# DLRM tower kernel: two more tables on the one-hot path, one-hot building split between VectorE and ScalarE, and buffers, PSUM banks and step order rearranged

A Trainium2 kernel in raw Bass, reviewed for correctness before it was run.

## The reference

~~~python
import numpy as np
import jax
import jax.numpy as jnp
def _softmax(x, axis=-1):
    return jax.nn.softmax(x, axis=axis)
def _gelu(x):
    return jax.nn.gelu(x, approximate=True)
def _silu(x):
    return jax.nn.silu(x)
def _sigmoid(x):
    return jax.nn.sigmoid(x)
def _layernorm(x, axis=-1, eps=1e-05):
    m = jnp.mean(x, axis=axis, keepdims=True)
    v = jnp.var(x, axis=axis, keepdims=True)
    return (x - m) / jnp.sqrt(v + eps)
def _scatter_add(tgt, idx, src, axis=0):
    return tgt.at[idx].add(src)
def _segment_sum(src, seg, n):
    return jax.ops.segment_sum(src, seg, n)
kernel_name = 'mk_dlrm_tower_d1_rec_r8_602d09'
def setup_inputs(seed: int=0):
    np.random.seed(seed)
    _w = jnp.asarray
    def _rec_inputs():
        import jax
        import jax.numpy as jnp
        _tk = jax.random.key(seed)
        dense_ctx = jax.random.normal(jax.random.fold_in(_tk, 190), (512, 16), jnp.float32)
        ids = jnp.stack([jax.random.randint(jax.random.fold_in(_tk, 200 + f), (512,), 0, v, jnp.int32) for f, v in enumerate([125000, 1000, 12500, 12500, 1250, 12500, 12500, 12500, 1250, 12500, 12500, 12500, 1000, 1000, 1250, 1000, 12500, 1000, 1250, 1000, 1000, 1000, 1000, 1000, 1000, 1000, 1000])], axis=1)
        tbl_0 = 0.05 * jax.random.normal(jax.random.fold_in(_tk, 500 + 0), (125000, 128), jnp.float32)
        tbl_1 = 0.05 * jax.random.normal(jax.random.fold_in(_tk, 500 + 1), (1000, 128), jnp.float32)
        tbl_2 = 0.05 * jax.random.normal(jax.random.fold_in(_tk, 500 + 2), (12500, 128), jnp.float32)
        tbl_3 = 0.05 * jax.random.normal(jax.random.fold_in(_tk, 500 + 3), (12500, 128), jnp.float32)
        tbl_4 = 0.05 * jax.random.normal(jax.random.fold_in(_tk, 500 + 4), (1250, 128), jnp.float32)
        tbl_5 = 0.05 * jax.random.normal(jax.random.fold_in(_tk, 500 + 5), (12500, 128), jnp.float32)
        tbl_6 = 0.05 * jax.random.normal(jax.random.fold_in(_tk, 500 + 6), (12500, 128), jnp.float32)
        tbl_7 = 0.05 * jax.random.normal(jax.random.fold_in(_tk, 500 + 7), (12500, 128), jnp.float32)
        tbl_8 = 0.05 * jax.random.normal(jax.random.fold_in(_tk, 500 + 8), (1250, 128), jnp.float32)
        tbl_9 = 0.05 * jax.random.normal(jax.random.fold_in(_tk, 500 + 9), (12500, 128), jnp.float32)
        tbl_10 = 0.05 * jax.random.normal(jax.random.fold_in(_tk, 500 + 10), (12500, 128), jnp.float32)
        tbl_11 = 0.05 * jax.random.normal(jax.random.fold_in(_tk, 500 + 11), (12500, 128), jnp.float32)
        tbl_12 = 0.05 * jax.random.normal(jax.random.fold_in(_tk, 500 + 12), (1000, 128), jnp.float32)
        tbl_13 = 0.05 * jax.random.normal(jax.random.fold_in(_tk, 500 + 13), (1000, 128), jnp.float32)
        tbl_14 = 0.05 * jax.random.normal(jax.random.fold_in(_tk, 500 + 14), (1250, 128), jnp.float32)
        tbl_15 = 0.05 * jax.random.normal(jax.random.fold_in(_tk, 500 + 15), (1000, 128), jnp.float32)
        tbl_16 = 0.05 * jax.random.normal(jax.random.fold_in(_tk, 500 + 16), (12500, 128), jnp.float32)
        tbl_17 = 0.05 * jax.random.normal(jax.random.fold_in(_tk, 500 + 17), (1000, 128), jnp.float32)
        tbl_18 = 0.05 * jax.random.normal(jax.random.fold_in(_tk, 500 + 18), (1250, 128), jnp.float32)
        tbl_19 = 0.05 * jax.random.normal(jax.random.fold_in(_tk, 500 + 19), (1000, 128), jnp.float32)
        tbl_20 = 0.05 * jax.random.normal(jax.random.fold_in(_tk, 500 + 20), (1000, 128), jnp.float32)
        tbl_21 = 0.05 * jax.random.normal(jax.random.fold_in(_tk, 500 + 21), (1000, 128), jnp.float32)
        tbl_22 = 0.05 * jax.random.normal(jax.random.fold_in(_tk, 500 + 22), (1000, 128), jnp.float32)
        tbl_23 = 0.05 * jax.random.normal(jax.random.fold_in(_tk, 500 + 23), (1000, 128), jnp.float32)
        tbl_24 = 0.05 * jax.random.normal(jax.random.fold_in(_tk, 500 + 24), (1000, 128), jnp.float32)
        tbl_25 = 0.05 * jax.random.normal(jax.random.fold_in(_tk, 500 + 25), (1000, 128), jnp.float32)
        tbl_26 = 0.05 * jax.random.normal(jax.random.fold_in(_tk, 500 + 26), (1000, 128), jnp.float32)
        _rk = jax.random.fold_in(_tk, 7)
        W_top1 = 0.0521996 * jax.random.normal(jax.random.fold_in(_tk, 801), (367, 512), jnp.float32)
        W_top2 = 0.0441942 * jax.random.normal(jax.random.fold_in(_tk, 802), (512, 256), jnp.float32)
        W_top3 = 0.0625 * jax.random.normal(jax.random.fold_in(_tk, 803), (256, 1), jnp.float32)
        b_top1 = jnp.zeros((512,), jnp.float32)
        b_top2 = jnp.zeros((256,), jnp.float32)
        return (dense_ctx, ids, tbl_0, tbl_1, tbl_2, tbl_3, tbl_4, tbl_5, tbl_6, tbl_7, tbl_8, tbl_9, tbl_10, tbl_11, tbl_12, tbl_13, tbl_14, tbl_15, tbl_16, tbl_17, tbl_18, tbl_19, tbl_20, tbl_21, tbl_22, tbl_23, tbl_24, tbl_25, tbl_26, W_top1, b_top1, W_top2, b_top2, W_top3)
    dense_ctx, ids, tbl_0, tbl_1, tbl_2, tbl_3, tbl_4, tbl_5, tbl_6, tbl_7, tbl_8, tbl_9, tbl_10, tbl_11, tbl_12, tbl_13, tbl_14, tbl_15, tbl_16, tbl_17, tbl_18, tbl_19, tbl_20, tbl_21, tbl_22, tbl_23, tbl_24, tbl_25, tbl_26, W_top1, b_top1, W_top2, b_top2, W_top3 = _rec_inputs()
    def _L0_rec_setup():
        import jax, jax.numpy as jnp
        import numpy as np
        def _tri_indices(num_feas):
            return np.array([i * num_feas + j for j in range(1, num_feas) for i in range(j)], dtype=np.int32)
        key = jax.random.key(seed)
        batch, num_feas, embed_dim = (2048, 27, 128)
        inputs = jax.random.normal(key, (batch, num_feas, embed_dim), dtype=jnp.float32)
        return {'inputs': inputs, 'num_feas': num_feas}
    _L0_rec_all = _L0_rec_setup()
    _L0_rec_in = {k: v for k, v in _L0_rec_all.items() if k in ()}
    del _L0_rec_all
    return {'dense_ctx': dense_ctx, 'ids': ids, 'tbl_0': tbl_0, 'tbl_1': tbl_1, 'tbl_2': tbl_2, 'tbl_3': tbl_3, 'tbl_4': tbl_4, 'tbl_5': tbl_5, 'tbl_6': tbl_6, 'tbl_7': tbl_7, 'tbl_8': tbl_8, 'tbl_9': tbl_9, 'tbl_10': tbl_10, 'tbl_11': tbl_11, 'tbl_12': tbl_12, 'tbl_13': tbl_13, 'tbl_14': tbl_14, 'tbl_15': tbl_15, 'tbl_16': tbl_16, 'tbl_17': tbl_17, 'tbl_18': tbl_18, 'tbl_19': tbl_19, 'tbl_20': tbl_20, 'tbl_21': tbl_21, 'tbl_22': tbl_22, 'tbl_23': tbl_23, 'tbl_24': tbl_24, 'tbl_25': tbl_25, 'tbl_26': tbl_26, 'W_top1': W_top1, 'b_top1': b_top1, 'W_top2': W_top2, 'b_top2': b_top2, 'W_top3': W_top3}
def reference(dense_ctx, ids, tbl_0, tbl_1, tbl_2, tbl_3, tbl_4, tbl_5, tbl_6, tbl_7, tbl_8, tbl_9, tbl_10, tbl_11, tbl_12, tbl_13, tbl_14, tbl_15, tbl_16, tbl_17, tbl_18, tbl_19, tbl_20, tbl_21, tbl_22, tbl_23, tbl_24, tbl_25, tbl_26, W_top1, b_top1, W_top2, b_top2, W_top3):
    import jax
    import jax.numpy as jnp
    def _L0_rec_ref(inputs, num_feas):
        import jax, jax.numpy as jnp
        import numpy as np
        def _tri_indices(num_feas):
            return np.array([i * num_feas + j for j in range(1, num_feas) for i in range(j)], dtype=np.int32)
        dot = jnp.einsum('bnd,bmd->bnm', inputs, inputs)
        idx = jnp.asarray(_tri_indices(num_feas))
        flat = dot.reshape(inputs.shape[0], num_feas * num_feas)
        return flat[:, idx]
    e = jnp.stack([tbl_0[ids[:, 0]], tbl_1[ids[:, 1]], tbl_2[ids[:, 2]], tbl_3[ids[:, 3]], tbl_4[ids[:, 4]], tbl_5[ids[:, 5]], tbl_6[ids[:, 6]], tbl_7[ids[:, 7]], tbl_8[ids[:, 8]], tbl_9[ids[:, 9]], tbl_10[ids[:, 10]], tbl_11[ids[:, 11]], tbl_12[ids[:, 12]], tbl_13[ids[:, 13]], tbl_14[ids[:, 14]], tbl_15[ids[:, 15]], tbl_16[ids[:, 16]], tbl_17[ids[:, 17]], tbl_18[ids[:, 18]], tbl_19[ids[:, 19]], tbl_20[ids[:, 20]], tbl_21[ids[:, 21]], tbl_22[ids[:, 22]], tbl_23[ids[:, 23]], tbl_24[ids[:, 24]], tbl_25[ids[:, 25]], tbl_26[ids[:, 26]]], axis=1)
    z = _L0_rec_ref(e, 27)
    z = z.reshape(z.shape[0], -1)
    h = jnp.concatenate([z, dense_ctx], axis=1)
    h = jnp.maximum(h @ W_top1 + b_top1, 0.0)
    h = jnp.maximum(h @ W_top2 + b_top2, 0.0)
    y = h @ W_top3
    return y
_drawn_inputs = setup_inputs
def setup_inputs(seed=0):
    import zlib
    import numpy as np
    out = dict(_drawn_inputs(seed))
    spreads = {'b_top1': (0.0, 0.1), 'b_top2': (0.0, 0.1)}
    factors = {}
    for name, (base, spread) in spreads.items():
        noise = np.random.default_rng([zlib.crc32(name.encode()), seed]).standard_normal(out[name].shape)
        drawn = base * np.exp(spread * noise) if base else spread * noise
        out[name] = jnp.asarray(drawn.astype(out[name].dtype))
    for name, factor in factors.items():
        out[name] = (out[name] * factor).astype(out[name].dtype)
    return out
~~~

## The kernel before

This version passed the check below.

~~~python
from contextlib import ExitStack
import numpy as np
import concourse.bass as bass
from concourse import mybir
P = 128
T = 4
B = T * P
F = 27
RING = F - 1
HALF = RING // 2
COLS = HALF + 1
DENSE = 16
H1, H2 = 512, 256
N1, N2 = H1 // P, H2 // P
KT = 4
LAST_K = 96
HOT = 11
CH = 8
PAIR = 2
ONEHOTS = 6
RAWS = 3
SPLITS = 4
PER = 4
GB = 16
WARM = 4
V = [125000, 1000, 12500, 12500, 1250, 12500, 12500, 12500, 1250, 12500, 12500, 12500, 1000,
     1000, 1250, 1000, 12500, 1000, 1250, 1000, 1000, 1000, 1000, 1000, 1000, 1000, 1000]
ROWS = 1000
HOT_F = [f for f in range(F) if V[f] == ROWS][:HOT]
GAT_F = [f for f in range(F) if f not in HOT_F]
ORDER = GAT_F + HOT_F
NG = len(GAT_F)
GG = [list(range(a, min(a + PER, NG))) for a in range(0, NG, PER)]
PAIRS = [list(range(a, min(a + PAIR, HOT))) for a in range(0, HOT, PAIR)]
F32 = mybir.dt.float32
F32R = mybir.dt.float32r
I32 = mybir.dt.int32
I16 = mybir.dt.int16
U32 = mybir.dt.uint32
ALU = mybir.AluOpType
ACT = mybir.ActivationFunctionType
STEPS = """
    hot 0 0, turn 0 0, hot 0 1, turn 0 1, hot 1 0, turn 0 2, hot 1 1, turn 0 3, hot 2 0, turn 1 0, turn 1 1,
    hot 2 1, turn 1 2, hot 3 0, turn 1 3, hot 3 1, turn 2 0, hot 4 0, turn 2 1, turn 2 2, hot 4 1, turn 2 3,
    hot 5 0, hot 5 1, dots 0 0, dots 0 1, turn 3 0, dots 1 0, dots 1 1, turn 3 1, l1 0, turn 3 2, dots 2 0, dots 2 1,
    l2 0, l1 1, l3 0, turn 3 3, l2 1, dots 3 0, dots 3 1, l3 1, l1 2, l2 2, l3 2, l1 3, l2 3, l3 3"""
STEPS = [(x.split()[0], *map(int, x.split()[1:])) for x in STEPS.split(",")]
TURNS = [x[1:] for x in STEPS if x[0] == "turn"]
def build(nc, ids, ids_hot, hot_rows, tables, dense, w1, w2, wb, consts, take_c, out):
    with ExitStack() as ctx:
        def sb(name, shape, dt=F32):
            return ctx.enter_context(nc.sbuf_tensor(name, shape, dt))
        def sem(name):
            return ctx.enter_context(nc.semaphore(name))
        ids_sb = sb("ids_sb", [P, T * F], I32)
        csb = sb("csb", [P, P + CH])
        mask = sb("mask", [P, HALF], I32)
        warm = sb("warm", [P, 512])
        idsb = sb("idsb", [P, HOT, B], I16)
        raw = sb("raw", [P, RAWS, CH * P])
        hi = sb("hi", [P, SPLITS, CH * P], F32R)
        lo = sb("lo", [P, SPLITS, CH * P], F32R)
        onehot = sb("onehot", [P, ONEHOTS, PAIR * B], F32R)
        E = sb("E", [P, T, NG, P])
        eT = sb("eT", [P, B, F])
        G = sb("G", [P, KT, B])
        w1_sb = sb("w1_sb", [P, KT, H1])
        w2_sb = sb("w2_sb", [P, N1, H2])
        wb_sb = sb("wb_sb", [P, 2 * N2])
        h1 = sb("h1", [P, 2, H1])
        h2 = sb("h2", [P, 2, H2])
        y = sb("y", [P, T])
        ident = csb[:, 0:P]
        ps = ctx.enter_context(nc.psum_tensor("ps", [P, 8, 512], F32))
        TURN, DOTS, L1, L2 = 2, 4, 0, 1
        ids_in, const_in, dense_in, w_in = sem("ids_in"), sem("const_in"), sem("dense_in"), sem("w_in")
        idsb_in = [sem(f"idsb_in{b}") for b in range(len(PAIRS))]
        raw_in = [sem(f"raw_in{k}") for k in range(HOT)]
        gathered = {(t, g): sem(f"gathered{t}_{g}") for t in range(T) for g in range(len(GG))}
        warm_set, G_zero = sem("warm_set"), sem("G_zero")
        hi_done, lo_done, idsp_done = sem("hi_done"), sem("lo_done"), sem("idsp_done")
        onehot_done, onehot_used = sem("onehot_done"), sem("onehot_used")
        hot_out = sem("hot_out")
        turn_done, turn_out = sem("turn_done"), sem("turn_out")
        dots_done, base_out, dots_out = sem("dots_done"), sem("base_out"), sem("dots_out")
        l1_done, l1_out = sem("l1_done"), sem("l1_out")
        l2_done, l2_out = sem("l2_done"), sem("l2_out")
        l3_done, l3_out, stored = sem("l3_done"), sem("l3_out"), sem("stored")
        block = ctx.enter_context(nc.Block())
        def hot_bank(b, j):
            return j
        def ids_bank(b):
            return 4 + 2 * (b % 2)
        def dots_bank(t):
            return DOTS + 2 * (t % 2)
        def spread(t, s, first, n):
            b0 = dots_bank(t)
            src = ps[32 * s:32 * s + F, b0:b0 + 2, 0:GB * F].rearrange("p b (g j) -> p j b g", j=F)
            return src[:, first:first + 4 * (n - 1) + 1:4, :, :]
        def place(t, s, m, n):
            c0 = t * P + 32 * s
            return G[32 * m:32 * m + F, 0:n, c0:c0 + 32].rearrange("p k (b g) -> p k b g", b=2)
        @block.sync
        def _(sp):
            sp.dma_start(ids_sb[:, :], ids).then_inc(ids_in, 16)
            sp.dma_start(raw[:, 0, :], hot_rows[:, 0, :]).then_inc(raw_in[0], 16)
            sp.dma_start(idsb[:, 0:PAIR, :], ids_hot[:, 0:PAIR, :].to_broadcast([P, PAIR, B])).then_inc(idsb_in[0], 16)
            sp.dma_start(raw[:, 1, :], hot_rows[:, 1, :]).then_inc(raw_in[1], 16)
            for b in range(1, len(PAIRS)):
                k0, k1 = PAIRS[b][0], PAIRS[b][-1] + 1
                sp.dma_start(idsb[:, k0:k1, :],
                             ids_hot[:, k0:k1, :].to_broadcast([P, k1 - k0, B])).then_inc(idsb_in[b], 16)
                for k in PAIRS[b]:
                    if k >= RAWS:
                        sp.wait_ge(lo_done, k - RAWS + 1)
                    sp.dma_start(raw[:, k % RAWS, :], hot_rows[:, k, :]).then_inc(raw_in[k], 16)
                if b == 2:
                    sp.wait_ge(G_zero, 1)
                    sp.dma_start(G[64:64 + DENSE + 1, KT - 1, :], dense).then_inc(dense_in, 16)
                    sp.dma_start(w1_sb[:, :, :], w1).then_inc(w_in, 16)
                    sp.dma_start(w2_sb[:, :, :], w2.rearrange("(k p) n -> p k n", p=P)).then_inc(w_in, 16)
                    sp.dma_start(wb_sb[:, :], wb).then_inc(w_in, 16)
                    sp.dma_start(mask[:, :], take_c).then_inc(w_in, 16)
            sp.wait_ge(l3_out, T)
            sp.dma_start(out.rearrange("(p t) f -> p (t f)", t=T), y[:, :]).then_inc(stored, 16)
            sp.wait_ge(stored, 16)
        @block.gpsimd
        def _(pool):
            pool.memset(warm[:, :], 0.0).then_inc(warm_set, 1)
            pool.wait_ge(ids_in, 16)
            for t in range(T):
                for g, slots in enumerate(GG):
                    for slot in slots:
                        f = ORDER[slot]
                        pool.indirect_dma_start(
                            out=E[:, t, slot, :], out_offset=None, in_=tables[f],
                            in_offset=bass.IndirectOffsetOnAxis(
                                ap=ids_sb[:, t * F + f:t * F + f + 1].bitcast(U32), axis=0),
                        ).then_inc(gathered[t, g], 16)
        @block.tensor
        def _(pe):
            def hot(b, half):
                if half == 0 and b:
                    pe.wait_ge(hot_out, PAIR * b)
                for c in range(half * CH // 2, (half + 1) * CH // 2):
                    u = CH * b + c
                    pe.wait_ge(onehot_done, u + 1)
                    for j, k in enumerate(PAIRS[b]):
                        if c == 0:
                            pe.wait_ge(lo_done, k + 1)
                        rows = slice(c * P, (c + 1) * P)
                        cols = onehot[:, u % ONEHOTS, j * B:(j + 1) * B]
                        acc = ps[:, hot_bank(b, j), :]
                        pe.matmul(acc, hi[:, k % SPLITS, rows], cols, start=(c == 0), stop=False)
                        mm = pe.matmul(acc, lo[:, k % SPLITS, rows], cols, start=False, stop=(c == CH - 1))
                    mm.then_inc(onehot_used, 1)
            def turn(t, g):
                i = TURNS.index((t, g))
                pe.wait_ge(gathered[t, g], 16 * len(GG[g]))
                if i >= 2:
                    pe.wait_ge(turn_out, i - 1)
                for q, slot in enumerate(GG[g]):
                    mm = pe.transpose(ps[:, TURN + i % 2, q * P:(q + 1) * P], E[:, t, slot, :], ident)
                mm.then_inc(turn_done, 1)
            def dots(t, half):
                if half == 0:
                    pe.wait_ge(turn_out, TURNS.index((t, len(GG) - 1)) + 1)
                    if t == 0:
                        pe.wait_ge(hot_out, HOT)
                    if t >= 2:
                        pe.wait_ge(dots_out, 4 * (t - 1))
                for g in range(GB):
                    for s in range(4):
                        c = t * P + 32 * s + GB * half + g
                        mm = pe.matmul(ps[32 * s:32 * s + F, dots_bank(t) + half, g * F:(g + 1) * F],
                                       eT[:, c, :], eT[:, c, :], start=True, stop=True)
                mm.then_inc(dots_done, 1)
            def layer1(t):
                if t == 0:
                    pe.wait_ge(w_in, 64)
                    pe.wait_ge(dense_in, 16)
                else:
                    pe.wait_ge(l1_out, t)
                pe.wait_ge(dots_out, 4 * (t + 1))
                for n in range(N1):
                    for k in range(KT):
                        rows = LAST_K if k == KT - 1 else P
                        mm = pe.matmul(ps[:, L1, n * P:(n + 1) * P], w1_sb[0:rows, k, n * P:(n + 1) * P],
                                       G[0:rows, k, t * P:(t + 1) * P], start=(n == 0 and k == 0),
                                       stop=(k == KT - 1), skip_group_check=True)
                mm.then_inc(l1_done, 1)
            def layer2(t):
                if t:
                    pe.wait_ge(l3_out, t)
                pe.wait_ge(l1_out, t + 1)
                for n in range(N2):
                    for k in range(N1):
                        mm = pe.matmul(ps[:, L2, n * P:(n + 1) * P], w2_sb[:, k, n * P:(n + 1) * P],
                                       h1[:, t % 2, k * P:(k + 1) * P], start=(n == 0 and k == 0),
                                       stop=(k == N1 - 1), skip_group_check=True)
                mm.then_inc(l2_done, 1)
            def layer3(t):
                pe.wait_ge(l2_out, t + 1)
                for k in range(N2):
                    mm = pe.matmul(ps[:, L2, H2:H2 + 1], h2[:, t % 2, k * P:(k + 1) * P],
                                   wb_sb[:, N2 + k:N2 + k + 1], start=(k == 0), stop=(k == N2 - 1))
                mm.then_inc(l3_done, 1)
            pe.wait_ge(warm_set, 1)
            for _ in range(WARM):
                pe.matmul(ps[:, 3, :], warm[:, 0:P], warm[:, :], start=True, stop=True)
            pe.wait_ge(const_in, 16)
            for kind, *x in STEPS:
                if kind == "hot":
                    hot(*x)
                elif kind == "turn":
                    turn(*x)
                elif kind == "dots":
                    dots(*x)
                elif kind == "l1":
                    layer1(*x)
                elif kind == "l2":
                    layer2(*x)
                else:
                    layer3(*x)
        @block.vector
        def _(dve):
            def low(k):
                dve.wait_ge(hi_done, k + 1)
                dve.tensor_tensor(lo[:, k % SPLITS, :], raw[:, k % RAWS, :],
                                  hi[:, k % SPLITS, :].bitcast(F32), ALU.subtract).then_inc(lo_done, 1)
            def columns(b, c):
                u, n = CH * b + c, len(PAIRS[b]) * B
                if c == 0:
                    dve.wait_ge(idsp_done, b + 1)
                if u >= ONEHOTS:
                    dve.wait_ge(onehot_used, u - ONEHOTS + 1)
                k0 = PAIRS[b][0]
                dve.tensor_scalar(onehot[:, u % ONEHOTS, 0:n],
                                  ps[:, ids_bank(b):ids_bank(b) + len(PAIRS[b]), :].rearrange("p k s -> p (k s)"),
                                  csb[:, P + c:P + c + 1], None, ALU.is_equal).then_inc(onehot_done, 1)
            dve.wait_ge(const_in, 16)
            for b in range(len(PAIRS)):
                for c in range(CH):
                    columns(b, c)
                    if b == 0 and c < len(PAIRS[0]):
                        low(PAIRS[0][c])
                    if b == 0 and c == 3:
                        dve.memset(G[:, :, :], 0.0).then_inc(G_zero, 1)
                    if b + 1 < len(PAIRS) and c in (4, 6) and (c - 4) // 2 < len(PAIRS[b + 1]):
                        low(PAIRS[b + 1][(c - 4) // 2])
            dve.wait_ge(w_in, 64)
            for t in range(T):
                for s in range(4):
                    dve.wait_ge(base_out, 4 * t + s + 1)
                    for m in range(4):
                        n = 4 if m == 0 else 3
                        op = dve.copy_predicated(
                            place(t, s, m, n),
                            mask[32 * m:32 * m + F, m:m + 4 * (n - 1) + 1:4].unsqueeze(2).unsqueeze(3)
                            .to_broadcast([F, n, 2, GB]), spread(t, s, m, n))
                    op.then_inc(dots_out, 1)
        @block.scalar
        def _(act):
            act.dma_start(csb[:, :], consts).then_inc(const_in, 16)
            def indices(b):
                act.wait_ge(idsb_in[b], 16)
                if b >= 2:
                    act.wait_ge(onehot_done, CH * (b - 1))
                k0, n = PAIRS[b][0], len(PAIRS[b])
                act.copy(ps[:, ids_bank(b):ids_bank(b) + n, :], idsb[:, k0:k0 + n, :]).then_inc(idsp_done, 1)
            def high(k):
                act.wait_ge(raw_in[k], 16)
                if k >= SPLITS:
                    act.wait_ge(onehot_used, CH * ((k - SPLITS) // PAIR + 1))
                act.copy(hi[:, k % SPLITS, :], raw[:, k % RAWS, :]).then_inc(hi_done, 1)
            high(0)
            indices(0)
            high(1)
            indices(1)
            high(2)
            high(3)
            for kind, a, b in ((*x, 0, 0)[:3] for x in STEPS):
                if kind == "hot" and b == 1:
                    if a + 2 < len(PAIRS):
                        indices(a + 2)
                    act.wait_ge(onehot_used, CH * (a + 1))
                    for j, k in enumerate(PAIRS[a]):
                        act.copy(eT[:, :, NG + k], ps[:, hot_bank(a, j), :]).then_inc(hot_out, 1)
                    for k in range(SPLITS + PAIR * a, min(SPLITS + PAIR * (a + 1), HOT)):
                        high(k)
                elif kind == "turn":
                    s0, ns = GG[b][0], len(GG[b])
                    i = TURNS.index((a, b))
                    act.wait_ge(turn_done, i + 1)
                    act.copy(eT[:, a * P:(a + 1) * P, s0:s0 + ns],
                             ps[:, TURN + i % 2, 0:ns * P].rearrange("p (f b) -> p b f", f=ns)).then_inc(turn_out, 1)
                elif kind == "dots" and b == 1:
                    act.wait_ge(dots_done, 2 * (a + 1))
                    for s in range(4):
                        for m in range(4):
                            n = 4 if m < 2 else 3
                            op = act.copy(place(a, s, m, n), spread(a, s, HALF + m, n))
                        op.then_inc(base_out, 1)
                elif kind == "l1":
                    act.wait_ge(l1_done, a + 1)
                    act.activation(h1[:, a % 2, :], ps[:, L1, :], ACT.Relu).then_inc(l1_out, 1)
                elif kind == "l2":
                    act.wait_ge(l2_done, a + 1)
                    for n in range(N2):
                        op = act.activation(h2[:, a % 2, n * P:(n + 1) * P], ps[:, L2, n * P:(n + 1) * P],
                                            ACT.Relu, bias=wb_sb[:, n:n + 1])
                    op.then_inc(l2_out, 1)
                elif kind == "l3":
                    act.wait_ge(l3_done, a + 1)
                    act.copy(y[:, a:a + 1], ps[:, L2, H2:H2 + 1]).then_inc(l3_out, 1)
def column_mask():
    mask = np.zeros((4, 32, HALF), np.int32)
    for k in range(HALF):
        mask[:, k + 1:k + HALF + 1, k] = 1
    return mask.reshape(P, HALF)
def first_layer_rows():
    rows = np.full((32, COLS), -1)
    for k in range(HALF):
        for i in range(RING):
            if i != k:
                j = k if k + 1 <= i <= k + HALF else k + HALF
                a, b = sorted((ORDER[i], ORDER[j]))
                rows[i, k] = b * (b - 1) // 2 + a
    for i in range(RING):
        a, b = sorted((ORDER[i], ORDER[RING]))
        rows[i, HALF] = b * (b - 1) // 2 + a
    assert sorted(rows[rows >= 0]) == list(range(F * (F - 1) // 2))
    return rows
def kernel(**inputs):
    import concourse.bacc as bacc
    from concourse.bass_utils import run_bass_kernel_spmd
    W1 = np.asarray(inputs["W_top1"])
    rows = first_layer_rows()
    w1 = np.zeros((4, 32, KT, H1), W1.dtype)
    for k in range(COLS):
        used = rows[:, k] >= 0
        w1[k % 4, used.nonzero()[0], k // 4] = W1[rows[used, k]]
    w1[2, 0:DENSE, KT - 1] = W1[F * (F - 1) // 2:]
    w1[2, DENSE, KT - 1] = np.asarray(inputs["b_top1"])
    ids = np.asarray(inputs["ids"])
    consts = np.concatenate([np.eye(P), CH * np.arange(P)[:, None] + np.arange(CH)], 1).astype(np.float32)
    hot_rows = np.zeros((HOT, P, CH * P), np.float32)
    for k, f in enumerate(HOT_F):
        hot_rows[k, 0:ROWS // CH] = np.asarray(inputs[f"tbl_{f}"]).reshape(ROWS // CH, CH * P)
    dense = np.ones((DENSE + 1, B), np.float32)
    dense[0:DENSE] = np.asarray(inputs["dense_ctx"]).reshape(P, T, DENSE).transpose(2, 1, 0).reshape(DENSE, B)
    arrays = {
        "ids": ids.reshape(P, T * F),
        "ids_hot": ids.reshape(P, T, F)[:, :, HOT_F].transpose(2, 1, 0).reshape(1, HOT, B).astype(np.int16),
        "hot_rows": hot_rows.transpose(1, 0, 2),
        "dense": dense,
        "w1": w1.reshape(P, KT, H1),
        "w2": inputs["W_top2"],
        "wb": np.concatenate([np.asarray(inputs["b_top2"]).reshape(N2, P).T,
                              np.asarray(inputs["W_top3"]).reshape(N2, P).T], 1),
        "consts": consts,
        "mask": column_mask(),
    }
    for f in GAT_F:
        arrays[f"tbl_{f}"] = inputs[f"tbl_{f}"]
    nc = bacc.Bacc("TRN2", target_bir_lowering=False, num_devices=1)
    aps = {}
    for name in arrays:
        a = arrays[name] = np.ascontiguousarray(arrays[name])
        aps[name] = nc.dram_tensor(f"in_{name}", a.shape, mybir.dt.from_np(a.dtype), kind="ExternalInput").ap()
    out = nc.dram_tensor("out", (B, 1), F32, kind="ExternalOutput").ap()
    build(nc, aps["ids"], aps["ids_hot"], aps["hot_rows"], {f: aps[f"tbl_{f}"] for f in GAT_F}, aps["dense"],
          aps["w1"], aps["w2"], aps["wb"], aps["consts"], aps["mask"], out)
    r = run_bass_kernel_spmd(nc, [{f"in_{n}": a for n, a in arrays.items()}], core_ids=[0])
    return r.results[0]["out"]
~~~

## The change

All thirteen 1000-row tables now go through the one-hot matmul, which leaves fourteen tables for indirect gathers. ScalarE takes one of the eight one-hot chunks of each pair (two in the last pair), computing Relu(1 - |id - row|) to relieve VectorE. One-hot slots are handed back in batches, and the broadcast ids sit in a three-slot ring. The activations `h1` and `h2` reuse `raw`, and the interaction dots rotate over three PSUM bank pairs so that they interleave with the MLP layers.

~~~diff
--- before.py
+++ after.py
@@ -13,9 +13,9 @@
 H1, H2 = 512, 256
 N1, N2 = H1 // P, H2 // P
 KT = 4
 LAST_K = 96
-HOT = 11
+HOT = 13
 CH = 8
 PAIR = 2
 ONEHOTS = 6
 RAWS = 3
@@ -31,20 +31,29 @@
 ORDER = GAT_F + HOT_F
 NG = len(GAT_F)
 GG = [list(range(a, min(a + PER, NG))) for a in range(0, NG, PER)]
 PAIRS = [list(range(a, min(a + PAIR, HOT))) for a in range(0, HOT, PAIR)]
+IDS = 3
+BY_ACT = [2 if b == len(PAIRS) - 1 else 1 for b in range(len(PAIRS))]
+BY_DVE = [CH - n for n in BY_ACT]
+FIRST = [sum(BY_DVE[:b]) for b in range(len(PAIRS) + 1)]
+GIVES = [[1, 3, n - 1] for n in BY_DVE]
+def gives_until(u):
+    b = max(x for x in range(len(PAIRS)) if FIRST[x] <= u)
+    return sum(map(len, GIVES[:b])) + sum(c < u - FIRST[b] for c in GIVES[b]) + 1
 F32 = mybir.dt.float32
 F32R = mybir.dt.float32r
 I32 = mybir.dt.int32
 I16 = mybir.dt.int16
 U32 = mybir.dt.uint32
 ALU = mybir.AluOpType
 ACT = mybir.ActivationFunctionType
 STEPS = """
-    hot 0 0, turn 0 0, hot 0 1, turn 0 1, hot 1 0, turn 0 2, hot 1 1, turn 0 3, hot 2 0, turn 1 0, turn 1 1,
-    hot 2 1, turn 1 2, hot 3 0, turn 1 3, hot 3 1, turn 2 0, hot 4 0, turn 2 1, turn 2 2, hot 4 1, turn 2 3,
-    hot 5 0, hot 5 1, dots 0 0, dots 0 1, turn 3 0, dots 1 0, dots 1 1, turn 3 1, l1 0, turn 3 2, dots 2 0, dots 2 1,
-    l2 0, l1 1, l3 0, turn 3 3, l2 1, dots 3 0, dots 3 1, l3 1, l1 2, l2 2, l3 2, l1 3, l2 3, l3 3"""
+    hot 0 0, turn 0 0, hot 0 1, turn 0 1, hot 1 0, turn 0 2, turn 0 3, hot 1 1, turn 1 0, hot 2 0, turn 1 1,
+    hot 2 1, turn 1 2, turn 1 3, hot 3 0, turn 2 0, hot 3 1, turn 2 1, hot 4 0, turn 2 2, turn 2 3, hot 4 1,
+    hot 5 0, turn 3 0, turn 3 1, hot 5 1, hot 6 0, turn 3 2, hot 6 1, turn 3 3,
+    dots 0 0, dots 0 1, dots 1 0, l1 0, dots 1 1, l2 0, dots 2 0, l1 1, dots 2 1, l3 0, dots 3 0, l2 1, dots 3 1,
+     l1 2, l3 1, l2 2, l3 2, l1 3, l2 3, l3 3"""
 STEPS = [(x.split()[0], *map(int, x.split()[1:])) for x in STEPS.split(",")]
 TURNS = [x[1:] for x in STEPS if x[0] == "turn"]
 def build(nc, ids, ids_hot, hot_rows, tables, dense, w1, w2, wb, consts, take_c, out):
     with ExitStack() as ctx:
@@ -52,48 +61,48 @@
             return ctx.enter_context(nc.sbuf_tensor(name, shape, dt))
         def sem(name):
             return ctx.enter_context(nc.semaphore(name))
         ids_sb = sb("ids_sb", [P, T * F], I32)
-        csb = sb("csb", [P, P + CH])
+        csb = sb("csb", [P, P + 2 * CH])
         mask = sb("mask", [P, HALF], I32)
-        warm = sb("warm", [P, 512])
-        idsb = sb("idsb", [P, HOT, B], I16)
+        idsb = sb("idsb", [P, IDS, PAIR, B], I16)
         raw = sb("raw", [P, RAWS, CH * P])
         hi = sb("hi", [P, SPLITS, CH * P], F32R)
         lo = sb("lo", [P, SPLITS, CH * P], F32R)
         onehot = sb("onehot", [P, ONEHOTS, PAIR * B], F32R)
+        away = sb("away", [P, PAIR * B])
+        onehot_a = sb("onehot_a", [P, 2, PAIR * B], F32R)
         E = sb("E", [P, T, NG, P])
         eT = sb("eT", [P, B, F])
         G = sb("G", [P, KT, B])
         w1_sb = sb("w1_sb", [P, KT, H1])
         w2_sb = sb("w2_sb", [P, N1, H2])
         wb_sb = sb("wb_sb", [P, 2 * N2])
-        h1 = sb("h1", [P, 2, H1])
-        h2 = sb("h2", [P, 2, H2])
+        h1 = raw[:, 0, :].rearrange("p (t n) -> p t n", t=2)
+        h2 = raw[:, 1, 0:2 * H2].rearrange("p (t n) -> p t n", t=2)
         y = sb("y", [P, T])
         ident = csb[:, 0:P]
         ps = ctx.enter_context(nc.psum_tensor("ps", [P, 8, 512], F32))
-        TURN, DOTS, L1, L2 = 2, 4, 0, 1
+        TURN, L1, L2, DOTS = 2, 0, 1, (4, 6, 2)
         ids_in, const_in, dense_in, w_in = sem("ids_in"), sem("const_in"), sem("dense_in"), sem("w_in")
         idsb_in = [sem(f"idsb_in{b}") for b in range(len(PAIRS))]
         raw_in = [sem(f"raw_in{k}") for k in range(HOT)]
         gathered = {(t, g): sem(f"gathered{t}_{g}") for t in range(T) for g in range(len(GG))}
-        warm_set, G_zero = sem("warm_set"), sem("G_zero")
-        hi_done, lo_done, idsp_done = sem("hi_done"), sem("lo_done"), sem("idsp_done")
-        onehot_done, onehot_used = sem("onehot_done"), sem("onehot_used")
-        hot_out = sem("hot_out")
+        G_zero = sem("G_zero")
+        hi_done, lo_done, ids_out = sem("hi_done"), sem("lo_done"), sem("ids_out")
+        onehot_done, onehot_given = sem("onehot_done"), sem("onehot_given")
+        away_done, onehot_a_done = sem("away_done"), sem("onehot_a_done")
+        pair_done, hot_out = sem("pair_done"), sem("hot_out")
         turn_done, turn_out = sem("turn_done"), sem("turn_out")
         dots_done, base_out, dots_out = sem("dots_done"), sem("base_out"), sem("dots_out")
         l1_done, l1_out = sem("l1_done"), sem("l1_out")
         l2_done, l2_out = sem("l2_done"), sem("l2_out")
         l3_done, l3_out, stored = sem("l3_done"), sem("l3_out"), sem("stored")
         block = ctx.enter_context(nc.Block())
-        def hot_bank(b, j):
-            return j
         def ids_bank(b):
             return 4 + 2 * (b % 2)
         def dots_bank(t):
-            return DOTS + 2 * (t % 2)
+            return DOTS[t % 3]
         def spread(t, s, first, n):
             b0 = dots_bank(t)
             src = ps[32 * s:32 * s + F, b0:b0 + 2, 0:GB * F].rearrange("p b (g j) -> p j b g", j=F)
             return src[:, first:first + 4 * (n - 1) + 1:4, :, :]
@@ -102,15 +111,15 @@
             return G[32 * m:32 * m + F, 0:n, c0:c0 + 32].rearrange("p k (b g) -> p k b g", b=2)
         @block.sync
         def _(sp):
             sp.dma_start(ids_sb[:, :], ids).then_inc(ids_in, 16)
-            sp.dma_start(raw[:, 0, :], hot_rows[:, 0, :]).then_inc(raw_in[0], 16)
-            sp.dma_start(idsb[:, 0:PAIR, :], ids_hot[:, 0:PAIR, :].to_broadcast([P, PAIR, B])).then_inc(idsb_in[0], 16)
-            sp.dma_start(raw[:, 1, :], hot_rows[:, 1, :]).then_inc(raw_in[1], 16)
-            for b in range(1, len(PAIRS)):
-                k0, k1 = PAIRS[b][0], PAIRS[b][-1] + 1
-                sp.dma_start(idsb[:, k0:k1, :],
-                             ids_hot[:, k0:k1, :].to_broadcast([P, k1 - k0, B])).then_inc(idsb_in[b], 16)
+            for b in range(len(PAIRS)):
+                k0, n = PAIRS[b][0], len(PAIRS[b])
+                if b >= IDS:
+                    sp.wait_ge(onehot_a_done, b - IDS + 1)
+                if b:
+                    sp.dma_start(idsb[:, b % IDS, 0:n, :],
+                                 ids_hot[:, k0:k0 + n, :].to_broadcast([P, n, B])).then_inc(idsb_in[b], 16)
                 for k in PAIRS[b]:
                     if k >= RAWS:
                         sp.wait_ge(lo_done, k - RAWS + 1)
                     sp.dma_start(raw[:, k % RAWS, :], hot_rows[:, k, :]).then_inc(raw_in[k], 16)
@@ -125,9 +134,8 @@
             sp.dma_start(out.rearrange("(p t) f -> p (t f)", t=T), y[:, :]).then_inc(stored, 16)
             sp.wait_ge(stored, 16)
         @block.gpsimd
         def _(pool):
-            pool.memset(warm[:, :], 0.0).then_inc(warm_set, 1)
             pool.wait_ge(ids_in, 16)
             for t in range(T):
                 for g, slots in enumerate(GG):
                     for slot in slots:
@@ -142,19 +150,28 @@
             def hot(b, half):
                 if half == 0 and b:
                     pe.wait_ge(hot_out, PAIR * b)
                 for c in range(half * CH // 2, (half + 1) * CH // 2):
-                    u = CH * b + c
-                    pe.wait_ge(onehot_done, u + 1)
+                    u = FIRST[b] + c
+                    if c < BY_DVE[b]:
+                        pe.wait_ge(onehot_done, u + 1)
+                    elif c == BY_DVE[b]:
+                        pe.wait_ge(onehot_a_done, b + 1)
                     for j, k in enumerate(PAIRS[b]):
                         if c == 0:
                             pe.wait_ge(lo_done, k + 1)
                         rows = slice(c * P, (c + 1) * P)
-                        cols = onehot[:, u % ONEHOTS, j * B:(j + 1) * B]
-                        acc = ps[:, hot_bank(b, j), :]
-                        pe.matmul(acc, hi[:, k % SPLITS, rows], cols, start=(c == 0), stop=False)
-                        mm = pe.matmul(acc, lo[:, k % SPLITS, rows], cols, start=False, stop=(c == CH - 1))
-                    mm.then_inc(onehot_used, 1)
+                        if c < BY_DVE[b]:
+                            cols = onehot[:, u % ONEHOTS, j * B:(j + 1) * B]
+                        else:
+                            a = (c - BY_DVE[b]) * len(PAIRS[b]) + j
+                            cols = onehot_a[:, b % 2, a * B:(a + 1) * B]
+                        pe.matmul(ps[:, j, :], hi[:, k % SPLITS, rows], cols, start=(c == 0), stop=False)
+                        mm = pe.matmul(ps[:, j, :], lo[:, k % SPLITS, rows], cols, start=False, stop=(c == CH - 1))
+                    if c in GIVES[b]:
+                        mm.then_inc(onehot_given, 1)
+                    elif c == CH - 1:
+                        mm.then_inc(pair_done, 1)
             def turn(t, g):
                 i = TURNS.index((t, g))
                 pe.wait_ge(gathered[t, g], 16 * len(GG[g]))
                 if i >= 2:
@@ -166,10 +183,12 @@
                 if half == 0:
                     pe.wait_ge(turn_out, TURNS.index((t, len(GG) - 1)) + 1)
                     if t == 0:
                         pe.wait_ge(hot_out, HOT)
-                    if t >= 2:
-                        pe.wait_ge(dots_out, 4 * (t - 1))
+                    if t == 2:
+                        pe.wait_ge(turn_out, len(TURNS))
+                    if t >= 3:
+                        pe.wait_ge(dots_out, 4 * (t - 2))
                 for g in range(GB):
                     for s in range(4):
                         c = t * P + 32 * s + GB * half + g
                         mm = pe.matmul(ps[32 * s:32 * s + F, dots_bank(t) + half, g * F:(g + 1) * F],
@@ -204,11 +223,11 @@
                 for k in range(N2):
                     mm = pe.matmul(ps[:, L2, H2:H2 + 1], h2[:, t % 2, k * P:(k + 1) * P],
                                    wb_sb[:, N2 + k:N2 + k + 1], start=(k == 0), stop=(k == N2 - 1))
                 mm.then_inc(l3_done, 1)
-            pe.wait_ge(warm_set, 1)
+            pe.wait_ge(G_zero, 1)
             for _ in range(WARM):
-                pe.matmul(ps[:, 3, :], warm[:, 0:P], warm[:, :], start=True, stop=True)
+                pe.matmul(ps[:, 3, :], G[:, 0, 0:P], G[:, 0, :], start=True, stop=True)
             pe.wait_ge(const_in, 16)
             for kind, *x in STEPS:
                 if kind == "hot":
                     hot(*x)
@@ -228,27 +247,25 @@
                 dve.wait_ge(hi_done, k + 1)
                 dve.tensor_tensor(lo[:, k % SPLITS, :], raw[:, k % RAWS, :],
                                   hi[:, k % SPLITS, :].bitcast(F32), ALU.subtract).then_inc(lo_done, 1)
             def columns(b, c):
-                u, n = CH * b + c, len(PAIRS[b]) * B
+                u, n = FIRST[b] + c, len(PAIRS[b])
                 if c == 0:
-                    dve.wait_ge(idsp_done, b + 1)
+                    dve.wait_ge(ids_out, b + 1)
                 if u >= ONEHOTS:
-                    dve.wait_ge(onehot_used, u - ONEHOTS + 1)
-                k0 = PAIRS[b][0]
-                dve.tensor_scalar(onehot[:, u % ONEHOTS, 0:n],
-                                  ps[:, ids_bank(b):ids_bank(b) + len(PAIRS[b]), :].rearrange("p k s -> p (k s)"),
+                    dve.wait_ge(onehot_given, gives_until(u - ONEHOTS))
+                dve.tensor_scalar(onehot[:, u % ONEHOTS, 0:n * B],
+                                  ps[:, ids_bank(b):ids_bank(b) + n, :].rearrange("p k s -> p (k s)"),
                                   csb[:, P + c:P + c + 1], None, ALU.is_equal).then_inc(onehot_done, 1)
+            dve.memset(G[:, :, :], 0.0).then_inc(G_zero, 1)
             dve.wait_ge(const_in, 16)
             for b in range(len(PAIRS)):
-                for c in range(CH):
+                for c in range(BY_DVE[b]):
                     columns(b, c)
                     if b == 0 and c < len(PAIRS[0]):
                         low(PAIRS[0][c])
-                    if b == 0 and c == 3:
-                        dve.memset(G[:, :, :], 0.0).then_inc(G_zero, 1)
-                    if b + 1 < len(PAIRS) and c in (4, 6) and (c - 4) // 2 < len(PAIRS[b + 1]):
-                        low(PAIRS[b + 1][(c - 4) // 2])
+                    if b + 1 < len(PAIRS) and c in (3, 5) and (c - 3) // 2 < len(PAIRS[b + 1]):
+                        low(PAIRS[b + 1][(c - 3) // 2])
             dve.wait_ge(w_in, 64)
             for t in range(T):
                 for s in range(4):
                     dve.wait_ge(base_out, 4 * t + s + 1)
@@ -260,35 +277,54 @@
                             .to_broadcast([F, n, 2, GB]), spread(t, s, m, n))
                     op.then_inc(dots_out, 1)
         @block.scalar
         def _(act):
+            act.dma_start(idsb[:, 0, :, :], ids_hot[:, 0:PAIR, :].to_broadcast([P, PAIR, B])).then_inc(idsb_in[0], 16)
             act.dma_start(csb[:, :], consts).then_inc(const_in, 16)
             def indices(b):
                 act.wait_ge(idsb_in[b], 16)
                 if b >= 2:
-                    act.wait_ge(onehot_done, CH * (b - 1))
-                k0, n = PAIRS[b][0], len(PAIRS[b])
-                act.copy(ps[:, ids_bank(b):ids_bank(b) + n, :], idsb[:, k0:k0 + n, :]).then_inc(idsp_done, 1)
+                    act.wait_ge(onehot_done, FIRST[b - 1])
+                n = len(PAIRS[b])
+                act.copy(ps[:, ids_bank(b):ids_bank(b) + n, :], idsb[:, b % IDS, 0:n, :]).then_inc(ids_out, 1)
             def high(k):
                 act.wait_ge(raw_in[k], 16)
                 if k >= SPLITS:
-                    act.wait_ge(onehot_used, CH * ((k - SPLITS) // PAIR + 1))
+                    act.wait_ge(pair_done, (k - SPLITS) // PAIR + 1)
                 act.copy(hi[:, k % SPLITS, :], raw[:, k % RAWS, :]).then_inc(hi_done, 1)
+            def columns(b):
+                n = len(PAIRS[b])
+                if b == 0:
+                    act.wait_ge(const_in, 16)
+                if b >= 2:
+                    act.wait_ge(pair_done, b - 1)
+                for x in range(BY_ACT[b]):
+                    c = BY_DVE[b] + x
+                    part = slice(x * n * B, (x + 1) * n * B)
+                    act.activation(away[:, part], idsb[:, b % IDS, 0:n, :].rearrange("p k s -> p (k s)"), ACT.Abs,
+                                   bias=csb[:, P + CH + c:P + CH + c + 1]).then_inc(away_done, 1)
+                used = BY_ACT[b] * n * B
+                act.wait_ge(away_done, sum(BY_ACT[:b + 1]))
+                act.activation(onehot_a[:, b % 2, 0:used], away[:, 0:used], ACT.Relu, bias=1.0,
+                               scale=-1.0).then_inc(onehot_a_done, 1)
+            indices(0)
             high(0)
-            indices(0)
             high(1)
             indices(1)
+            columns(0)
             high(2)
             high(3)
             for kind, a, b in ((*x, 0, 0)[:3] for x in STEPS):
                 if kind == "hot" and b == 1:
                     if a + 2 < len(PAIRS):
                         indices(a + 2)
-                    act.wait_ge(onehot_used, CH * (a + 1))
+                    act.wait_ge(pair_done, a + 1)
                     for j, k in enumerate(PAIRS[a]):
-                        act.copy(eT[:, :, NG + k], ps[:, hot_bank(a, j), :]).then_inc(hot_out, 1)
+                        act.copy(eT[:, :, NG + k], ps[:, j, :]).then_inc(hot_out, 1)
                     for k in range(SPLITS + PAIR * a, min(SPLITS + PAIR * (a + 1), HOT)):
                         high(k)
+                    if a + 1 < len(PAIRS):
+                        columns(a + 1)
                 elif kind == "turn":
                     s0, ns = GG[b][0], len(GG[b])
                     i = TURNS.index((a, b))
                     act.wait_ge(turn_done, i + 1)
@@ -342,9 +378,10 @@
         w1[k % 4, used.nonzero()[0], k // 4] = W1[rows[used, k]]
     w1[2, 0:DENSE, KT - 1] = W1[F * (F - 1) // 2:]
     w1[2, DENSE, KT - 1] = np.asarray(inputs["b_top1"])
     ids = np.asarray(inputs["ids"])
-    consts = np.concatenate([np.eye(P), CH * np.arange(P)[:, None] + np.arange(CH)], 1).astype(np.float32)
+    numbers = CH * np.arange(P)[:, None] + np.arange(CH)
+    consts = np.concatenate([np.eye(P), numbers, -numbers], 1).astype(np.float32)
     hot_rows = np.zeros((HOT, P, CH * P), np.float32)
     for k, f in enumerate(HOT_F):
         hot_rows[k, 0:ROWS // CH] = np.asarray(inputs[f"tbl_{f}"]).reshape(ROWS // CH, CH * P)
     dense = np.ones((DENSE + 1, B), np.float32)
~~~

## The check

The check is the build for the chip, then a run in the instruction-level simulator with its race detector on. The run must end, and the outputs must be finite and agree with the reference within bounds. The ways it can end:

A. it passes
B. a data race: two accesses to the same memory (SBUF, PSUM or DRAM) that nothing orders, a PSUM bank conflict among them
C. a semaphore race: a wait that different increments can meet, or an increment or clear that is not ordered with a wait and can change what the wait sees
D. deadlock or hang: instructions wait on each other for ever, whether the build finds the cycle, the simulator stops, or the run times out
E. NaN or inf turns up in an output or on the way
F. wrong values: finite, but they differ from the reference by more than the check allows
G. a read of memory that was never written or still holds another tile's data, or an access out of bounds
H. the build refuses the kernel: no space, an operand or instruction that the hardware rules do not allow, or a check of the builder such as low-precision accumulation
I. the chip stops the program with an error

## The review, before the run

Constants: thirteen entries of `V` equal 1000, so `NG` is 14, `GG` has sizes 4, 4, 4, 2, and there are seven pairs, the last holding only k=12. `BY_DVE` is 7 six times and then 6. `FIRST` is 0, 7, 14, 21, 28, 35, 42, 48.

**One-hot ring, the place of least trust.** Six slots; chunk u overwrites chunk u-6 after `dve.wait_ge(onehot_given, gives_until(u - ONEHOTS))`. PE gives at chunks 1, 3, 6 (1, 3, 5 in the last pair). `gives_until` counts the gives before chunk c and adds one, so it names the first give at or after c. For example, u=10 needs chunk 4 of pair 0, which is give 3 at chunk 6. For u=13 it needs chunk 0 of pair 1, which is give 4 at chunk 1. Each awaited give needs only one-hots older than u, so there is no cycle. The last pair waits for at most 18, exactly what six pairs give.

**ScalarE one-hots.** `away` is written by Abs and read by Relu after `away_done` reaches 1..6 and then 8, matching `BY_ACT`. The next Abs comes after `pair_done`, which PE reaches only after `onehot_a_done`, so the overwrite is ordered. `onehot_a[b % 2]` is rewritten after `pair_done >= b-1`, so pair b-2 is finished. PE's offset `(c - BY_DVE[b]) * len(PAIRS[b]) + j` matches `part`, including the single-table last pair with two chunks. All 1024 columns are written each time.

**idsb ring.** SP refills after `onehot_a_done >= b-2`. `indices(b)` precedes `columns(b)` on ScalarE, so both readers are done. SP's waits for pairs 3..6 ask for 1..4, each produced by `columns(b-3)` two hot pairs before ScalarE needs that refill.

**hi, lo, raw.** `high(k)` for k>=4 waits for `pair_done` of the pair holding k-4, and `low(k)` follows `hi_done`. `raw` refills wait for `lo_done >= k-2`. `h1` and `h2` overlay raw slots 0 and 1, last used by k=12 and k=10. ScalarE writes `h1` only after `l1_done`; PE reaches that after `lo_done >= 13`. The views fit: 2x512 and 2x256.

**PSUM.**
- Hot uses banks 0 and 1 and waits for `hot_out`: 12 before pair 6, 13 before the dots.
- ids use banks 4 to 7. ScalarE rewrites after `onehot_done >= FIRST[b-1]`, so pair b-2 has been fully read.
- Dots 0 and 1 take banks 4 to 7 after PE has consumed all 48 VectorE one-hots.
- Dots 2 takes banks 2 and 3 after `turn_out >= 16`.
- Dots 3 returns to banks 4 and 5 after `dots_out >= 4`, which implies ScalarE's reads too.
- L1 and L2 keep their `l1_out`, `l2_out` and `l3_out` guards.

**Step order.** All 14 hot halves, 16 turns and 8 dots halves appear. In the tail, `l1 0` sits between the halves of dots 1 and needs only `dots_out >= 4`. `l1 1` needs 8, and ScalarE handles `dots 1 1` before `l1 1`. `l2 1` needs `l3_out >= 1`, and ScalarE does `l3 0` earlier. `h1` and `h2` double buffers are free when rewritten. No cycle found.

**Warm-up.** PE reads `G[:, 0, :]` after `G_zero`. The dense DMA writes block `KT - 1` only, so the bytes are disjoint. Memset now leads VectorE's stream, so SP's `G_zero` wait is met early.

**Space.** About 193,600 bytes per partition against about 198,700 before, so the build has room.

**Numerics.** Ids and row numbers are small integers, so Abs and 1 - away are exact, and Relu yields 0 or 1, exact in F32R. Constants widen to 144 columns on both sides. `first_layer_rows` follows the new `ORDER`.

**Residual doubt.** `ACT.Abs` on int16 input and the immediate `bias=1.0` have no precedent in the earlier version. The Trainium skill's "ScalarE: Activation LUTs" lists abs among the functions in every table set and allows immediate scale and bias.

Chances: A 86%, B 4%, C 1%, D 2%, E 1%, F 2%, G 1%, H 3%, I 0%.

Forecast: A.

## The result

The version passed the check. It also gave the right result on a Trainium2 chip.

## Why

The run shows that the build accepts the kernel, the race detector stays quiet, and the values are right in simulation and on a chip. Which line does the work is read from the code. No run with a part left out is shown.

**One-hot ring.** VectorE now waits on batched gives. PE gives at chunks 1, 3 and 6 of a pair with seven VectorE chunks, and `gives_until` returns the first give at or after the chunk being overwritten. Chunk u=6 overwrites u=0 and waits for 1. Chunk u=10 overwrites u=4 and waits for 3, the give at chunk 6. Without the `+ 1`, u=6 would wait for 0 and could write slot 0 under PE's reads (not run).

**Possible cycle through `low`.** After chunk 3 of pair b, VectorE runs `low(2b+2)` and stops for `hi_done`. For k >= 4, `high(k)` waits for `pair_done >= b`, meaning that pairs 0 to b-1 are finished.
- Their VectorE chunks all come earlier in VectorE's code.
- `columns(b-1)` on ScalarE comes before this `high`.
- The `indices(b+1)` placed ahead of it waits for `FIRST[b]` one-hots, also issued earlier.

So none of these waits points forward.

**`pair_done`.** PE signals it in `elif c == CH - 1`, behind `if c in GIVES[b]`. That works because `BY_ACT` is at least 1, so the last give falls on chunk 6 or 5. With `BY_ACT` 0, chunk 7 would be in `GIVES` and `pair_done` would never be signalled for that pair (not run).

**Ids ring.** Each slot of `idsb` has two readers on ScalarE: `indices(b)`, and after it the Abs in `columns(b)`. SP refills after `sp.wait_ge(onehot_a_done, b - IDS + 1)`, which follows the later reader. Waiting on `ids_out` instead would leave the Abs reads of pairs 1 to 3 unguarded; pair 0's is already behind SP's wait for `lo_done` to reach 3 (not run).

**Last pair.** It holds one table and two ScalarE chunks. Writer and reader both stride by the real width: `part = slice(x * n * B, (x + 1) * n * B)` and `a = (c - BY_DVE[b]) * len(PAIRS[b]) + j`. With `PAIR` in the second line, the second chunk would ask for columns 1024 to 1535 of a 1024-column slot (not run).

**Shared storage.** `h1` lies over raw slot 0, last read by `low(12)`. PE starts pair 6 only after `lo_done` reaches 13, and layer 1 follows, so ScalarE's `h1` write after `l1_done` is behind that read. `h2` lies over slot 1, last used by k=10, which is earlier still.

**Dots banks.** Dots 2 takes the turn banks 2 and 3 after `pe.wait_ge(turn_out, len(TURNS))`. Without it the generic wait would ask for only 12 of 16. In this `STEPS` order `l1 0` already implies the rest, because ScalarE evacuates `turn 3 3` before the base copies of dots 0. Dots 3 waits for `dots_out >= 4`; `l1 1`, earlier on PE, has already waited for 8.

**Numerics.** Ids stay below 1000 and row numbers below 1024, so `Abs` of the difference is an exact integer. `Relu` of 1 minus it is exactly 1 on a match and 0 elsewhere.

**Not settled.** Nothing shown measures speed, or shows that every wait is needed.

## On a chip

A simulator pass by itself leaves open the chip's own timing. Here the stated correct result on a Trainium2 chip covers the values of that run; the Trainium skill's "ScalarE: Activation LUTs" gives both functions a table budget of 1 ULP. How often the chip run was repeated is not shown.

## The review in hindsight

The forecast was right. The deciding steps were the counts: `FIRST` worked out to 48, `gives_until` tried at u=10 and u=13, the final wait of 18 matched against the gives of six pairs, and each reused buffer followed to its last reader, as in "`h1` and `h2` overlay raw slots 0 and 1, last used by k=12 and k=10".

One argument was shorter than its conclusion. "Each awaited give needs only one-hots older than u, so there is no cycle" leaves out that VectorE also stops inside `low`, for `hi_done`, and that `high` waits for `pair_done`. The chain closes, but it had to be followed through `indices(b+1)` and `columns(b-1)` on ScalarE.

The doubt about `ACT.Abs` on int16 input and the immediate `bias=1.0` was fairly kept as a residual. The build, the simulator and the chip accepted both.

## What to carry to other kernels

When per-item semaphores become batched ones, compute the awaited count for several concrete items and check that the batch covers the item and is signalled before the waiter's own output is needed. When a resident buffer becomes a ring, or storage is shared, find the last reader of each slot on each engine and check that the wait follows all of them. When the last group is smaller, check that writer and reader use the same real width.
